# A change to a kernel

A Trainium2 kernel in raw Bass. Each change is traced through the code before it is run; then its result is given, and at the end why.

## The inputs

From the reference program:

~~~python
kernel_name = 'mk_lm_tower_d2_tok_ids768_r4_53eee7'
~~~

The reference program's inputs, by name, type and shape:

~~~text
x: int32 [16, 128]
mask_BS_i1_0: int32 [16, 128]
L0_tok_tok_table: float32 [30522, 192]
L0_tok_seg_table: float32 [2, 192]
L0_tok_pos_table: float32 [128, 192]
L0_tok_gamma: float32 [192]
L0_tok_beta: float32 [192]
L0_attn_w_norm1: float32 [192]
L0_attn_W_in: float32 [384, 192]
L0_attn_W_gate: float32 [384, 192]
L0_attn_W_xproj: float32 [128, 384]
L0_attn_W_dt: float32 [384, 96]
L0_attn_b_dt: float32 [384]
L0_attn_A_log: float32 [384, 16]
L0_attn_D_skip: float32 [384]
L0_attn_W_out: float32 [192, 384]
L0_attn_w_ffn_norm: float32 [192]
L0_attn_W_up: float32 [512, 192]
L0_attn_W_gate_ffn: float32 [512, 192]
L0_attn_W_down: float32 [192, 512]
L0_ffn_W1: float32 [8, 768, 192]
L0_ffn_b1: float32 [8, 768]
L0_ffn_W2: float32 [8, 192, 768]
L0_ffn_b2: float32 [8, 192]
L0_ffn_Wr1: float32 [192, 192]
L0_ffn_br1: float32 [192]
L0_ffn_Wr2: float32 [8, 192]
L0_ffn_br2: float32 [8]
L1_attn_c_attn_w: float32 [192, 576]
L1_attn_c_attn_b: float32 [576]
L1_attn_c_proj_w: float32 [192, 192]
L1_attn_c_proj_b: float32 [192]
L1_ffn_gate_w: float32 [16, 192]
L1_ffn_w1: float32 [16, 512, 192]
L1_ffn_w2: float32 [16, 192, 512]
L1_ffn_w3: float32 [16, 512, 192]
L1_ffn_sw1: float32 [1024, 192]
L1_ffn_sw2: float32 [192, 1024]
L1_ffn_sw3: float32 [1024, 192]
~~~

## The kernel

This version passes the check below. Parts that the changes do not touch are left out, as marked.

~~~python
import itertools
from contextlib import ExitStack
import concourse.bass as bass
from concourse import mybir
F32 = mybir.dt.float32
I32 = mybir.dt.int32
BF16 = mybir.dt.bfloat16
ACT = mybir.ActivationFunctionType
ALU = mybir.AluOpType
AXX = mybir.AxisListType.X
ds = bass.ds
P = 128
B = 16
D = 192
KH = 96
CT = 4
NCH = B // CT
CN = CT * P
NST = 16
DG = 3
FF0 = 4
E0, E1 = 8, 16
# ... lines 23 to 28 left out
def blocks_needed(experts):
    n = 2 * B * P // P + experts - 1
    return n + n % 2
NB0, NB1 = blocks_needed(E0), blocks_needed(E1)
REG = (B + 1) * P
C_ID, C_TRI, C_ONE, C_CAUSAL = 0, 128, 256, 384
C_REV = 512
# ... lines 36 to 42 stand in the diff
V_N1, V_NF, V_BR1, V_BDT, V_DSK, V_BQK, V_ALOG, V_END = 0, 2, 4, 6, 9, 12, 18, 18 + DG * NST
def tower(nc, tok, seg, tok_tab, seg_tab, pos_tab, consts, rows, cols, w_pick, w_in, w_gate, w_x, w_dt, w_out,
          w_up, w_gf, w_down, w_r1, w_r2, w_qk, w_v, w_proj, w_g, w_s1, w_s3, w_s2, e0_in, e0_out, e1_in, e1_out,
          out):
    with ExitStack() as ctx:
        def sb(name, shape, dt=F32):
            return ctx.enter_context(nc.sbuf_tensor(name, shape, dt))
# ... lines 50 to 60 stand in the diff
        row = sb("row", [P, R_END])
        col = sb("col", [P, V_END])
        pos = sb("pos", [P, D])
        pick = sb("pick", [P, K_END])
        wreg = sb("wreg", [P, 7936])
        def carve(shapes):
# ... lines 67 to 80 left out
        wr2 = sb("wr2", [KH, 2, E0])
        wg = sb("wg", [KH, 2, E1])
        ew_in_all = [sb(f"ew_in{k}", [P, 2048]) for k in range(2)]
        ew_out = [sb(f"ew_out{k}", [P, EF0 * D + EF0 + D]) for k in range(2)]
        mr = sb("mr", [P, CT, D])
        nr = sb("nr", [P, CT, D])
        xT = sb("xT", [KH, 2, CN])
        xTF_all = sb("xTF", [P, 2 * CN])
        xTF = xTF_all[0:KH, :].rearrange("p (k t) -> p k t", k=2)
        xd = xTF_all[:, 0:CN]
        l_rms = sb("l_rms", [P, CT])
        n_rstd = sb("n_rstd", [P, CT])
        n_shift = sb("n_shift", [P, CT])
        x_rms = sb("x_rms", [P, B])
        st = sb("st", [P, 2 * CT, 6])
        mv = sb("mv", [P, 2 * CT, 2])
        vv, vh, yy, tt = [sb(n, [P, 2 * CT]) for n in ("vv", "vh", "yy", "tt")]
        ti = sb("ti", [P, 2 * CT], I32)
        arena = sb("arena", [P, 24576])
        def part(n, words, parts=P):
            return arena[0:parts, n:n + words]
        def wide(n):
            return part(n * 1536, 1536).rearrange("p (g t) -> p g t", g=DG)
        zT, dtT, uT = [wide(0), wide(1)], wide(2), [wide(4), wide(5)]
        upT = [part(4608 + CN * n, CN) for n in range(2)]
        tA, yT = wide(6), wide(7)
        dec = [part(12288 + 1024 * n, 1024) for n in range(3)]
        hid = [part(15360 + 1024 * n, 1024) for n in range(3)]
        raw = [part(18432, 1024), part(19456, 1024), ew_in_all[1][:, 0:1024]]
        hc = [ew_in_all[0][:, 0:1024], ew_in_all[0][:, 1024:2048], ew_out[0][:, 0:1024], ew_out[1][:, 0:1024]]
        actT0 = part(20480, FF0 * CN).rearrange("p (f t) -> p f t", f=FF0)
# ... lines 112 to 119 stand in the diff
        sm = [part(n, H * P).rearrange("p (b a k) -> p b a k", b=4, a=3) for n in (10240, 13824)]
        pT = [part(n, H * P).rearrange("p (h q) -> p h q", h=H) for n in (11776, 15360)]
        xTS = xTF
        rden = part(13312, H)
        smax = part(13328, H)
        actT1 = part(17920, SF * CN).rearrange("p (f t) -> p f t", f=SF)
        EW = 11264
        e_in = [[w[0:KH, :] for w in ew_in_all] + [part(EW + step * x, n, KH) for x in range(2)]
                for step, n in ((2886, 1536), (2816, 2048))]
# ... lines 129 to 135 stand in the diff
        sc1 = sb("sc1", [P, B, E1])
        sc0 = sc1[:, :, 0:E0]
        hot_all = [sb(f"hot{r}", [P, B * E1]) for r in range(2)]
        row_f = sb("row_f", [P, 2, B])
        row_i = sb("row_i", [P, 2, B], I32)
# ... lines 141 to 151 stand in the diff
            return part(9216 + 256 * n, words)
        def tiles_by(words, t0, nt, ne):
            return words[:, t0 * ne:(t0 + nt) * ne].rearrange("p (t e) -> p t e", e=ne)
        ident = cst[:, C_ID:C_ID + P]
        bproj_b = row[:, R_BP:R_BP + D].rearrange("p (a d) -> p a d", a=1).broadcast_to((P, CT, D))
        s_idx, s_sm, s_wa, s_wb = sem("s_idx"), sem("s_sm"), sem("s_wa"), sem("s_wb")
        s_emb = [sem(f"s_emb{c}") for c in range(3)]
        s_ready, s_neg = sem("s_ready"), sem("s_neg")
# ... lines 160 to 165 left out
        s_raw, s_dtw = [sem(f"s_raw{k}") for k in range(3)], [sem(f"s_dtw{g}") for g in range(DG)]
# ... lines 167 to 171 left out
        s_mask, s_rank, s_row, s_dl, s_ex, s_zid, s_pos, s_gw, s_zero = [[sem(f"{n}{m}") for m in range(2)] for n in
                                                                    ("s_mask", "s_rank", "s_row", "s_dl", "s_ex", "s_zid", "s_pos", "s_gw", "s_zero")]
        s_scat = [sem(f"s_scat{m}") for m in range(2)]
# ... lines 175 to 180 left out
        s_bt, s_bx, s_bh, s_ba, s_by, s_yb = [[sem(f"{n}{m}") for m in range(2)] for n in ("s_bt", "s_bx", "s_bh", "s_ba", "s_by", "s_yb")]
        s_bg = sem("s_bg")
        s_ybf = [sem(f"s_ybf{k}") for k in range(2)]
        s_yo = [[sem(f"s_yo_{m}{k}") for k in range(2)] for m in range(2)]
        s_g = [sem(f"s_g{m}") for m in range(2)]
        t_xn, t_xnT, t_xT, t_qk, t_qkT, t_v, t_vr = [sem(n) for n in ("t_xn", "t_xnT", "t_xT", "t_qk", "t_qkT", "t_v", "t_vr")]
# ... lines 187 to 192 stand in the diff
        U_BANK, Y_BANK, W_BANKS = (0, 2), 6, (7, 5, 4)
        def place(k):
            c, n = divmod(k, PAIRS)
            g, m = divmod(n, PAIRS // DG)
            return c, g, m // 2, m % 2
        enter_at = {0: [("eturn", 0), ("eturn", 1)], 1: [("egate", 0)], 2: [("egate", 1)], 3: [("egate", 2)], 6: [("ez", 0)],
# ... lines 199 to 233 left out
        HT, HN = CT // 2, CN // 2
# ... lines 235 to 240 left out
        def _(sp):
            sp.dma_start(tok_i[:, :], tok).then_inc(s_idx, 16)
            sp.dma_start(seg_i[:, :], seg).then_inc(s_idx, 16)
            small = [(pos[:, :], pos_tab), (row[:, :], rows.broadcast_to((P, R_END))), (col[:, :], cols), (cst[:, :], consts)]
# ... lines 245 to 249 left out
            for dst, src in small:
                sp.dma_start(dst, src).then_inc(s_sm, 16)
            for dst, src in first:
                sp.dma_start(dst, src).then_inc(s_wa, 16)
            def expert_loads(m, ne, nb, t_in, t_out, n_in, n_out):
                sp.wait_ge(s_zid[m], 1)
                sp.dma_start(sorted_rows[m][ne * REG:ne * REG + P, :], zero[:, :]).then_inc(s_zero[m], 16)
                with sp.Fori(0, ne // 2) as e:
                    at = [sp.value_load(zid[0:1, ds(e * 2 + k, 1)], min_val=0, max_val=ne * REG - P) for k in range(2)]
                    for r in at:
                        sp.dma_start(sorted_rows[m][ds(r, P), :], zero[:, :]).then_inc(s_zero[m], 16)
                sp.wait_ge(s_pos[m], 1)
                with sp.Fori(0, nb // 4) as i:
                    for j in range(4):
                        e = sp.value_load(eid[0:1, ds(i * 4 + j, 1)], min_val=0, max_val=ne - 1)
                        sp.wait_ge(s_w1f[j], i + QUADS[m] + 1)
                        sp.nop(nofuse=True)
                        sp.dma_start(e_in[m][j][:, 0:n_in], t_in[ds(e, 1), :, :].rearrange("a p n -> (a p) n"))\
                          .then_inc(s_w1[j], 16)
                        sp.wait_ge(s_w2f[j], i + QUADS[m] + 1)
                        sp.nop(nofuse=True)
                        sp.dma_start(e_out[m][j][:, 0:n_out], t_out[ds(e, 1), :, :].rearrange("a p n -> (a p) n"))\
                          .then_inc(s_w2[j], 16)
            def store_dt(c, g):
                sp.wait_ge(s_dt, DG * c + g + 1)
                for r in range(4):
                    sp.dma_start(dt_rows[c][4 * g:4 * g + 4, r // 2, :, (r % 2) * CN:(r % 2 + 1) * CN],
                                 dtT[32 * r:32 * r + 32, g, :]).then_inc(s_dtw[g], 16)
            def spread_dt(k):
                c, g, i, half = place(k)
                if k % 8 == 0:
                    sp.wait_ge(s_dtw[g], 64 * (c + 1))
                if k >= 3:
                    sp.wait_ge(s_dec, 2 * (k - 2))
                sp.dma_start(raw[k % 3], dt_rows[c][4 * g + i, half:half + 1].broadcast_to((NST, 8, 2 * CN))).then_inc(s_raw[k % 3], 16)
            for g in range(DG):
                store_dt(0, g)
            for k in range(NCH * PAIRS):
                c, n = divmod(k, PAIRS)
                if c + 1 < NCH and n in (21, 22, 23):
                    store_dt(c + 1, n - 21)
                spread_dt(k)
# ... lines 292 to 299 stand in the diff
                  .then_inc(s_out, 16)
            sp.wait_ge(s_out, NCH * 16)
        @block.gpsimd
        def _(pool):
            pool.wait_ge(s_idx, 32)
            def embed(c, tiles=range(CT)):
                for t in [c * CT + j for j in tiles]:
                    pool.indirect_dma_start(h_rows[:, t, :], None, tok_tab, bass.IndirectOffsetOnAxis(tok_i[:, t:t + 1], 0))\
                        .then_inc(s_emb[min(c, 2)], 16)
                    pool.indirect_dma_start(x_rows[:, t, :], None, seg_tab, bass.IndirectOffsetOnAxis(seg_i[:, t:t + 1], 0))\
                        .then_inc(s_emb[min(c, 2)], 16)
            def spread_row(ap, n):
                return ap.rearrange("p (a d) -> p a d", a=1).broadcast_to((P, n * CT, D))
            def embed_sum(c):
                h = h_rows[:, c * CT:(c + 1) * CT, :]
                pool.tensor_tensor(h, h, x_rows[:, c * CT:(c + 1) * CT, :], ALU.add)
                pool.drain()
            def embed_pos(c):
                h = h_rows[:, c * CT:(c + 1) * CT, :]
                pool.tensor_tensor(h, h, spread_row(pos[:, :], 1), ALU.add)
                pool.drain().then_inc(s_fsum, 1)
            def embed_gamma(c):
                h = h_rows[:, c * CT:(c + 1) * CT, :]
                pool.tensor_tensor(h, h, spread_row(row[:, R_GAM:R_GAM + D], 1), ALU.mult)
                pool.drain()
            def embed_beta(c):
                h = h_rows[:, c * CT:(c + 1) * CT, :]
                pool.tensor_tensor(h, h, spread_row(row[:, R_BET:R_BET + D], 1), ALU.add)
# ... lines 328 to 337 stand in the diff
                pool.tensor_tensor(dtT[:, g, :], dtT[:, g, :], tA[:, g, :], ALU.add)
                pool.drain().then_inc(s_dt, 1)
            def gate_z(c, g):
                pool.wait_ge(s_raws, DG * (c - 1) + g + 1)
                z = zT[c % 2][:, g, :]
                pool.tensor_tensor(z, z, tA[:, g, :], ALU.mult)
                pool.drain().then_inc(s_z, 1)
            def scale_z(c, g):
                pool.tensor_tensor(uT[c % 2][:, g, :], dtT[:, g, :], zT[c % 2][:, g, :], ALU.mult).then_inc(s_u, 1)
            def add_mamba(c, x):
                rows, mine = slice(c * CT + 2 * x, c * CT + 2 * x + 2), slice(2 * x, 2 * x + 2)
                pool.wait_ge(s_mr, 2 * c + x + 1)
                pool.tensor_tensor(h_rows[:, rows, :], h_rows[:, rows, :], mr[:, mine, :], ALU.add).then_inc(s_hm, 1)
            def leave_act(c, f):
                pool.wait_ge(s_up, FF0 * c + f + 1)
                pool.tensor_tensor(actT0[:, f, :], actT0[:, f, :], upT[f % 2], ALU.mult).then_inc(s_act, 1)
            def add_scores_bias(c):
                pool.wait_ge(s_sc0, c + 1)
                sc = sc0[:, c * CT:(c + 1) * CT, :]
                pool.tensor_tensor(sc, sc, row[:, R_BR2:R_BR2 + E0].rearrange("p (a e) -> p a e", a=1).broadcast_to((P, CT, E0)),
                                   ALU.add).then_inc(s_ch, 1)
            def weigh_hidden(k):
# ... lines 360 to 365 left out
                pool.tensor_tensor(hc[k % 4].rearrange("p (x t) -> p x t", x=2), hid[k % 3].rearrange("p (x t) -> p x t", x=2),
                                   Ct[c % 2].rearrange("p (a t) -> p a t", a=1).broadcast_to((P, 2, CN)), ALU.mult)\
# ... lines 368 to 371 left out
            pool.wait_ge(s_emb[0], 2 * CT * 16)
# ... lines 373 to 377 left out
            pool.wait_ge(s_emb[1], 2 * CT * 16)
# ... lines 379 to 388 left out
            for c in range(NCH):
                for n in range(PAIRS):
                    weigh_hidden(c * PAIRS + n)
                    if c == 0:
                        if n < CT:
                            embed(3, (n,))
                        if n == 5:
                            pool.wait_ge(s_emb[2], 4 * CT * 16)
# ... lines 397 to 430 left out
                        leave_act(c - 1, (14, 15, 20, 21).index(n))
                    if c == NCH - 1:
                        if n in (12, 14):
                            leave_act(c - 1, n - 12)
                            leave_act(c - 1, n - 11)
# ... lines 436 to 476 stand in the diff
            act.activation(neg_a, col[:, V_ALOG:V_END].rearrange("p (g s) -> p g s", g=DG), ACT.Exp).then_inc(s_neg, 1)
            act.wait_ge(s_ready, 1)
            def filled(*job):
                bank, n = seats[job]
                act.wait_ge(s_wfull[bank], n + 1)
                return bank
            def enter_scale(c):
                act.wait_ge(s_rms, c + 1)
                for j in range(CT):
                    t = c * CT + j
                    act.activation(nr[:, j, :], x_rows[:, t, :], ACT.Copy, scale=x_rms[:, t:t + 1])
# ... lines 488 to 545 left out
            def leave_down(c, x):
                b = filled("ldown", c, x)
                rows = slice(c * CT + 2 * x, c * CT + 2 * x + 2)
                act.activation(h_rows[:, rows, :], ps[:, b, 0:2 * D].rearrange("p (j d) -> p j d", j=2), ACT.Copy)\
                   .then_inc(s_wfree[b], 1)
                act.drain().then_inc(s_hx, 1)
            def leave_norm(c):
                act.wait_ge(s_ln, c + 1)
                for j in range(CT):
                    t = c * CT + j
                    act.activation(x_rows[:, t, :], h_rows[:, t, :], ACT.Identity, bias=n_shift[:, j:j + 1], scale=n_rstd[:, j:j + 1])
# ... lines 557 to 565 left out
            def leave_score(c, _):
                b = filled("lscore", c, 0)
                act.activation(sc0[:, c * CT:(c + 1) * CT, :], ps[:, b, 0:CT * E0].rearrange("p (j e) -> p j e", e=E0), ACT.Copy)\
                   .then_inc(s_wfree[b], 1)
                act.drain().then_inc(s_sc0, 1)
            def decay(k):
# ... lines 572 to 574 left out
                for x in range(2):
                    j = (g * 4 + i) * 4 + 2 * half + x
                    act.wait_ge(s_raw[k % 3], 16 * (k // 3 + 1))
                    o = dec[k % 3][:, x * CN:(x + 1) * CN].rearrange("p (b t) -> p b t", b=CT)
                    t = raw[k % 3][:, x * CN:(x + 1) * CN].rearrange("p (b t) -> p b t", b=CT)
# ... lines 580 to 638 left out
            def route_exp(m, ne):
                act.wait_ge(s_dl[m], 1)
                act.activation(rb(3, B), rb(2, B), ACT.Exp)
                if m:
                    act.activation(rb(5, B * ne), rb(4, B * ne), ACT.Exp)
                act.drain().then_inc(s_ex[m], 1)
            def load_row(m, ne, b, k, turn):
                act.wait_ge(s_xbf[k], turn)
                act.nop(nofuse=True)
                r = act.value_load(rid[0:1, b], min_val=0, max_val=ne * REG)
                act.dma_start(xb[k], sorted_rows[m][ds(r, P), :]).then_inc(s_xb[k], 16)
            def first_rows(m, ne):
                act.wait_ge(s_pos[m], 1)
                act.wait_ge(s_zero[m], (ne + 1) * 16)
                act.wait_ge(s_scat[m], 2 * B * 16)
                for k in range(2):
                    load_row(m, ne, slice(k, k + 1), k, HALVES[m] + 1)
            route_exp(0, E0)
            first_rows(0, E0)
            def relu_quad(i, more):
                for j in range(4):
                    k, w = j % 2, e_out[0][j]
                    if k == 0 and (more or j == 0):
                        for n in range(2):
                            load_row(0, E0, ds(i * 4 + j + 2 + n, 1), n, i * 2 + j // 2 + 2)
# ... lines 664 to 669 left out
            with act.Fori(0, NB0 // 4 - 1) as i:
                relu_quad(i, True)
            relu_quad(NB0 // 4 - 1, False)
# ... lines 673 to 700 left out
            with act.Fori(1, NCH) as i:
# ... lines 702 to 704 left out
            route_exp(1, E1)
            for f in range(3, SF):
                shared_silu(NCH - 1, f, last_banks)
            first_rows(1, E1)
            def silu_pair(i, more):
                if more:
                    for k in range(2):
                        load_row(1, E1, ds(i * 2 + 2 + k, 1), k, i + HALVES[1] + 2)
# ... lines 713 to 720 left out
        def _(pe):
# ... lines 722 to 861 left out
            pe.wait_ge(s_ready, 1)
# ... lines 863 to 938 left out
            def expert_blocks(m, nb, fg, gated):
                if m == 0:
                    for k in range(2):
                        pe.sem_inc(s_xbf[k], 1)
                    for j in range(4):
                        pe.sem_inc(s_w1f[j], 1)
                        pe.sem_inc(s_w2f[j], 1)
# ... lines 946 to 1000 left out
            def attention_chunk(i, first, final):
# ... lines 1002 to 1076 left out
                if final:
                    pe.wait_ge(t_act, (i - 1) * SF + SF)
                    route_ranks(1, E1, 1, (NCH - 1) * CT, 0)
# ... lines 1080 to 1084 left out
                for j in range(CT):
                    last = accumulate(ps[:, 6, j * E1:(j + 1) * E1], [(xTS[:, k, j * P:(j + 1) * P], wg[:, k, :]) for k in range(2)])
# ... lines 1087 to 1091 left out
            with pe.Fori(1, NCH - 1) as i:
# ... lines 1093 to 1100 left out
            route_ranks(1, E1, 2, CT, 6)
            route_totals(1, E1, 7)
# ... lines 1103 to 1109 left out
            expert_blocks(1, NB1, EF1, True)
        @block.vector
        def _(ve):
            def rstd(out, n, eps, rms):
                v, h, y, t = vv[:, 0:n], vh[:, 0:n], yy[:, 0:n], tt[:, 0:n]
                if rms:
                    ve.tensor_tensor(t, mv[:, 0:n, 0], mv[:, 0:n, 0], ALU.mult)
                    ve.drain()
                    ve.scalar_tensor_tensor(out=v, in0=t, scalar=eps, in1=mv[:, 0:n, 1], op0=ALU.add, op1=ALU.add)
                else:
                    ve.tensor_scalar(v, mv[:, 0:n, 1], eps, None, ALU.add)
                ve.drain()
                ve.tensor_scalar(ti[:, 0:n], v.bitcast(I32), 1, None, ALU.logical_shift_right)
                ve.tensor_scalar(h, v, -0.5, None, ALU.mult)
                ve.drain()
                ve.tensor_scalar(y.bitcast(I32), ti[:, 0:n], -1.0, float(0x5f3759df), ALU.mult, ALU.add)
                for step in range(3):
                    ve.drain()
                    ve.tensor_tensor(t, y, y, ALU.mult)
                    ve.drain()
                    ve.tensor_tensor(t, t, h, ALU.mult)
                    ve.drain()
                    ve.scalar_tensor_tensor(out=out if step == 2 else y, in0=t, scalar=1.5, in1=y, op0=ALU.add, op1=ALU.mult)
# ... lines 1133 to 1140 left out
            def norm(dst, src, eps, rms=False, n=CT):
                moments(src, n)
                rstd(yy[:, 0:n], n, eps, rms)
                for j in range(n):
                    if rms:
                        ve.tensor_scalar(dst[:, j, :], src[:, j, :], yy[:, j:j + 1], None, ALU.mult)
                    else:
                        ve.tensor_scalar(dst[:, j, :], src[:, j, :], mv[:, j, 0:1], yy[:, j:j + 1], ALU.subtract, ALU.mult)
# ... lines 1149 to 1152 left out
            ve.memset(zero[:, :], 0.0)
# ... lines 1154 to 1157 left out
            for g in range(DG):
                ve.tensor_scalar(diag_d[:, g, :], ident, col[:, V_DSK + g:V_DSK + g + 1], None, ALU.mult)
# ... lines 1160 to 1165 left out
            def embed_rows(c, n):
                ve.wait_ge(s_femb, c + n)
                x = x_rows[:, c * CT:(c + n) * CT, :]
# ... lines 1169 to 1171 left out
                ve.tensor_tensor(tt[:, 0:m], yy[:, 0:m], yy[:, 0:m], ALU.mult)
                ve.drain()
                ve.tensor_tensor(mv[:, 0:m, 1], tt[:, 0:m], mv[:, 0:m, 1], ALU.mult)
# ... lines 1175 to 1182 left out
            def leave_norm(c):
# ... lines 1184 to 1186 left out
                ve.scalar_tensor_tensor(out=n_shift[:, :], in0=mv[:, 0:CT, 0], scalar=-1.0, in1=n_rstd[:, :], op0=ALU.mult, op1=ALU.mult)
                ve.drain().then_inc(s_ln, 1)
            def route_picks(m, ne, t0, nt):
                sc = sc1[:, t0:t0 + nt, 0:ne]
                hot = [tiles_by(h[:, :], t0, nt, ne) for h in hot_all]
                tmp, rest, before = [tiles_by(rt(n), 0, nt, ne) for n in (0, 3, 2)]
                both = tiles_by(rt(1), 0, nt, ne)
                key = rt(4, nt)
                rev = cst[:, C_REV:C_REV + ne].rearrange("p (a e) -> p a e", a=1).broadcast_to((P, nt, ne))
                def per_tile(ap):
                    return ap.rearrange("p (t a) -> p t a", a=1).broadcast_to((P, nt, ne))
                for r, scores in ((0, sc), (1, rest)):
                    top = best[:, r, t0:t0 + nt]
                    ve.tensor_reduce(top, scores, AXX, ALU.max)
# ... lines 1201 to 1203 left out
                    ve.tensor_tensor(tmp, tmp, rev, ALU.mult)
                    ve.drain()
                    ve.tensor_reduce(key, tmp, AXX, ALU.max)
# ... lines 1207 to 1209 left out
                    if r == 0:
                        ve.scalar_tensor_tensor(out=rest, in0=hot[0], scalar=NEG, in1=sc, op0=ALU.mult, op1=ALU.add)
                        ve.drain()
                ve.tensor_tensor(both, hot[0], hot[1], ALU.add)
                ve.tensor_copy(before[:, 0, :], seen_all[:, 0:ne])
                ve.drain()
                for t in range(nt):
                    after = before[:, t + 1, :] if t + 1 < nt else seen_all[:, 0:ne]
                    ve.tensor_tensor(after, before[:, t, :], both[:, t, :], ALU.add)
                    ve.drain()
                ve.drain().then_inc(s_mask[m], 1)
            def route_places(m, ne, n, t0, nt, bank, seat_free=None):
                ve.wait_ge(s_rank[m], n)
                where = tiles_by(rt(0), 0, nt, ne)
                first = cst[:, C_REG:C_REG + ne].rearrange("p (a e) -> p a e", a=1).broadcast_to((P, nt, ne))
                ve.tensor_tensor(where, ps[:, bank, 0:nt * ne].rearrange("p (t e) -> p t e", e=ne), first, ALU.add)
# ... lines 1226 to 1229 left out
                for r in range(2):
                    ve.tensor_tensor(tiles_by(rt(3 + r), 0, nt, ne), where, tiles_by(hot_all[r][:, :], t0, nt, ne), ALU.mult)
                ve.drain()
                for r in range(2):
                    ve.tensor_reduce(row_f[:, r, t0:t0 + nt], tiles_by(rt(3 + r), 0, nt, ne), AXX, ALU.add)
                ve.drain()
                ve.tensor_copy(row_i[:, :, t0:t0 + nt], row_f[:, :, t0:t0 + nt])
# ... lines 1237 to 1243 stand in the diff
                ve.tensor_tensor(over, total.rearrange("p (e a) -> p e a", a=1).broadcast_to((P, ne, B)),
                                 cst[:, C_THR:C_THR + B].rearrange("p (a t) -> p a t", a=1).broadcast_to((P, ne, B)), ALU.is_gt)
                ve.tensor_tensor(zid[:, 0:ne], total[0:1, :], cst[0:1, C_REG:C_REG + ne], ALU.add)
                ve.drain().then_inc(s_zid[m], 1)
                ve.tensor_reduce(blocks, over, AXX, ALU.add)
                ve.drain()
                ve.tensor_tensor_scan(last, cst[:, C_ONE:C_ONE + ne], blocks, 0.0, ALU.mult, ALU.add)
                ve.drain()
                past, theirs = [arena[0:1, n:n + nb * ne].rearrange("p (b e) -> p b e", e=ne) for n in (15360, 16384)]
                num, done = [arena[0:1, n:n + nb] for n in (17408, 17472)]
                block = cst[0:1, C_BLK:C_BLK + nb]
                ve.tensor_tensor(past, last[0:1, :].rearrange("p (a e) -> p a e", a=1).broadcast_to((1, nb, ne)),
                                 block.rearrange("p (b a) -> p b a", a=1).broadcast_to((1, nb, ne)), ALU.is_le)
                ve.drain()
                ve.tensor_tensor(theirs, past, blocks[0:1, :].rearrange("p (a e) -> p a e", a=1).broadcast_to((1, nb, ne)), ALU.mult)
                ve.tensor_reduce(num, past, AXX, ALU.add)
                ve.drain()
                ve.tensor_reduce(done, theirs, AXX, ALU.add)
                ve.tensor_scalar(eid[:, 0:nb], num, float(ne - 1), None, ALU.min)
                ve.drain()
                ve.tensor_tensor(done, block, done, ALU.subtract)
                ve.tensor_scalar(num, num, float(REG), None, ALU.mult)
                ve.drain()
                ve.scalar_tensor_tensor(out=num, in0=done, scalar=float(P), in1=num, op0=ALU.mult, op1=ALU.add)
# ... lines 1268 to 1287 stand in the diff
                if m:
                    ve.tensor_tensor(tiles_by(rb(4), 0, B, ne), sc1[:, :, :],
                                     first.rearrange("p (t a) -> p t a", a=1).broadcast_to((P, B, ne)), ALU.subtract)
                ve.drain().then_inc(s_dl[m], 1)
                ve.wait_ge(s_ex[m], 1)
                if m:
                    ve.tensor_reduce(rb(6, B), tiles_by(rb(5), 0, B, ne), AXX, ALU.add)
                else:
                    ve.tensor_scalar(rb(6, B), rb(3, B), 1.0, None, ALU.add)
                ve.drain()
                ve.reciprocal(gate_w[:, 0, :], rb(6, B))
                ve.drain()
                ve.tensor_tensor(gate_w[:, 1, :], gate_w[:, 0, :], rb(3, B), ALU.mult)
                ve.drain().then_inc(s_gw[m], 1)
            def scan_pair(k):
# ... lines 1303 to 1307 left out
                ve.tensor_tensor(bx, bx, Bt[c % 2].rearrange("p (a t) -> p a t", a=1).broadcast_to((P, 2, CN)), ALU.mult)
# ... lines 1309 to 1312 left out
                ve.tensor_tensor_scan(hid[k % 3], dec[k % 3], bx.rearrange("p x t -> p (x t)"), 0.0, ALU.mult, ALU.add)\
# ... lines 1314 to 1317 left out
            ve.tensor_scalar(neg_a, neg_a, -1.0, None, ALU.mult)
            ve.drain().then_inc(s_ready, 1)
            for g in range(DG):
# ... lines 1321 to 1323 left out
                ve.tensor_tensor(zT[0][:, g, :], ps[:, bank, :], tA[:, g, :], ALU.mult).then_inc(s_wfree[bank], 1)
# ... lines 1325 to 1327 left out
            for k in range(NCH * PAIRS):
# ... lines 1329 to 1340 left out
                if c == NCH - 1:
                    if n == 10:
                        ve.wait_ge(s_ch, 2)
                        route_picks(0, E0, 0, 2 * CT)
                    if n == 13:
                        bank = seats["rank", c - 1, 1][0]
                        route_places(0, E0, 1, 0, 2 * CT, bank, s_wfree[bank])
# ... lines 1348 to 1351 left out
            def half_rows(x):
                ve.wait_ge(h_op, x + 1)
                rows, mine = half_tiles(x)
                ve.tensor_tensor(mr[:, mine, :], x_rows[:, rows, :], ps[:, 4 * x, 0:HT * D].rearrange("p (j d) -> p j d", j=HT), ALU.add)
# ... lines 1356 to 1358 left out
                ve.tensor_tensor(h_rows[:, rows, :], h_rows[:, rows, :], mr[:, mine, :], ALU.add)
            def half_xT(x):
                ve.wait_ge(h_hfT, x + 1)
                for k in range(2):
                    ve.tensor_scalar(xT[:, k, half_cols(x)], ps[0:KH, 4 * x + 1, k * HN:(k + 1) * HN],
                                     col[0:KH, V_NF + k:V_NF + k + 1], None, ALU.mult)
                ve.drain().then_inc(s_fT, 1)
            def half_act(x, f):
                ve.wait_ge(s_sl, (LAST + x) * FF0 + f + 1)
                o = actT0[:, f, half_cols(x)]
                ve.tensor_tensor(o, o, ps[:, 4 * x + 2 + f % 2, 0:HN], ALU.mult).then_inc(s_act, 1)
            def half_norm(x):
                ve.wait_ge(h_dn, x + 1)
                rows, mine = half_tiles(x)
                ve.tensor_tensor(h_rows[:, rows, :], h_rows[:, rows, :], ps[:, 4 * x, 0:HT * D].rearrange("p (j d) -> p j d", j=HT), ALU.add)
                ve.drain()
                norm(x_rows[:, rows, :], h_rows[:, rows, :], LN_EPS, n=HT)
# ... lines 1376 to 1380 left out
            def half_scores(x):
                ve.wait_ge(h_sc, x + 1)
                rows, mine = half_tiles(x)
                ve.tensor_tensor(sc0[:, rows, :], ps[:, 4 * x + 3, 0:HT * E0].rearrange("p (j e) -> p j e", e=E0),
                                 row[:, R_BR2:R_BR2 + E0].rearrange("p (a e) -> p a e", a=1).broadcast_to((P, HT, E0)), ALU.add)
                ve.drain().then_inc(s_ch, 1)
            ve.wait_ge(s_ch, LAST)
            route_picks(0, E0, 2 * CT, CT)
            half_rows(0)
            half_xT(0)
            route_places(0, E0, 2, 2 * CT, CT, 6)
# ... lines 1392 to 1407 left out
            route_picks(0, E0, 3 * CT, CT)
            route_places(0, E0, 3, 3 * CT, CT, 6)
            route_blocks(0, E0, 4, NB0, 5)
            route_weights(0, E0)
            def expert_rows_out(m, nb, gated):
                if m == 0:
                    for k in range(2):
                        ve.sem_inc(s_ybf[k], 1)
                def turn(i, h):
                    for k in range(2):
# ... lines 1418 to 1423 stand in the diff
                        for k in range(2):
                            ve.wait_ge(s_bg, i * 4 + 2 * h + k + 1)
                            ve.tensor_tensor(hbT[k][:, 0:EF1, :], hbT[k][:, 0:EF1, :],
                                             ps[:, 2 + 2 * k, :].rearrange("p (f t) -> p f t", f=EF1), ALU.mult)
                            ve.drain().then_inc(s_ba[m], 1)
                    if h == 0:
                        turn(i, 1)
                    elif more:
                        turn(i + 1, 0)
                    for k in range(2):
# ... lines 1434 to 1439 stand in the diff
                            last = ve.tensor_tensor(yb[k], ps[:, 5 + k, 0:D], e_out[0][j][:, EF0 * D + EF0:EF0 * D + EF0 + D], ALU.add)
                        last.then_inc(s_yb[m], 1)
                        ve.drain().then_inc(s_w2f[j], 1)
                turn(0, 0)
                with ve.Fori(0, nb // 4 - 1) as i:
                    pair(i, 0, True)
                    pair(i, 1, True)
                pair(nb // 4 - 1, 0, True)
                pair(nb // 4 - 1, 1, False)
# ... lines 1449 to 1459 stand in the diff
            ve.memset(vr[:, :, :, HD:HD + 1], 1.0)
            def joined(i):
                ve.wait_ge(s_ready, i + 2)
                hr = lambda j: h_rows[:, ds(i * CT + j, 1), :]
                add_experts(0, hr, hr, i * CT)
                norm(ar, h_rows[:, ds(i * CT, CT), :], LN_EPS)
                ve.drain().then_inc(t_xn, 1)
            def shared_mul(i, f, banks):
                ve.wait_ge(t_u, i * SF + f + 1)
                ve.wait_ge(t_sl, i * SF + f + 1)
                ve.tensor_tensor(actT1[:, f, :], actT1[:, f, :], ps[:, banks[f][1], :], ALU.mult).then_inc(t_act, 1)
            def shared_rows(i, bank):
                ve.wait_ge(t_dn, i + 1)
                h = h_rows[:, ds(i * CT, CT), :].rearrange("p (b j) d -> p b j d", b=2)
                ve.tensor_tensor(h, h, rows_of(bank), ALU.add)
                ve.drain().then_inc(t_ch, 1)
            def attention_chunk(i, first, more):
                chunk = h_rows[:, ds(i * CT, CT), :]
# ... lines 1478 to 1483 left out
                ve.tensor_tensor(chunk, chunk, bproj_b, ALU.add)
                if more:
                    joined(i + 1)
                else:
                    route_picks(1, E1, 0, (NCH - 1) * CT)
                ve.wait_ge(t_v, i + 1)
                for b in range(2):
                    ve.tensor_tensor(vr[:, 2 * b:2 * b + 2, :, 0:HD],
                                     ps[:, b, 0:2 * D].rearrange("p (t h d) -> p t h d", t=2, h=H),
                                     row[:, R_BV:R_BV + D].rearrange("p (a h d) -> p a h d", a=1, h=H).broadcast_to((P, 2, H, HD)),
                                     ALU.add)
# ... lines 1495 to 1497 left out
                def masked(t):
# ... lines 1499 to 1501 left out
                    ve.tensor_tensor(sm[t % 2], ps[:, 2:6, 0:3 * P].rearrange("p b (a k) -> p b a k", a=3), causal, ALU.add)
                    ve.drain().then_inc(t_ms, 1)
                    ve.tensor_reduce(smax.rearrange("p (b a) -> p b a", b=4), sm[t % 2], AXX, ALU.max)
                    ve.drain()
                    ve.tensor_tensor(sm[t % 2], sm[t % 2], smax.rearrange("p (b a k) -> p b a k", b=4, k=1)
                                     .broadcast_to((P, 4, 3, P)), ALU.subtract)
                    ve.drain().then_inc(t_sm, 1)
                def over_sums(t):
# ... lines 1510 to 1513 left out
                    ve.tensor_tensor(nr[:, t, :].rearrange("p (h d) -> p h d", h=H), o[:, :, 0:HD],
                                     rden.rearrange("p (h a) -> p h a", a=1).broadcast_to((P, H, HD)), ALU.mult)
# ... lines 1516 to 1529 left out
                rows = chunk.rearrange("p (b j) d -> p b j d", b=2)
                ve.tensor_tensor(rows, rows, rows_of(4), ALU.add)
# ... lines 1532 to 1534 left out
                ve.tensor_copy(x_rows[:, ds(i * CT, CT), :], nr[:, :, :])
                if not first:
                    shared_rows(i - 1, 2)
                if not more:
                    route_places(1, E1, 1, 0, (NCH - 1) * CT, 0)
# ... lines 1540 to 1543 left out
                ve.tensor_copy(sc1[:, ds(i * CT, CT), :], ps[:, 6, 0:CT * E1].rearrange("p (j e) -> p j e", e=E1))
                ve.drain().then_inc(t_rsr, 1)
            ve.memset(seen_all[:, :], 0.0)
            joined(0)
            attention_chunk(0, True, True)
            with ve.Fori(1, NCH - 1) as i:
                attention_chunk(i, False, True)
            attention_chunk(NCH - 1, False, False)
            route_picks(1, E1, (NCH - 1) * CT, CT)
            for f in range(3):
                shared_mul(NCH - 1, f, last_banks)
            route_places(1, E1, 2, (NCH - 1) * CT, CT, 6)
            route_blocks(1, E1, 3, NB1, 7)
            route_weights(1, E1)
# ... lines 1558 to 1560 left out
            expert_rows_out(1, NB1, True)
            with ve.Fori(0, NCH) as i:
                ve.wait_ge(s_ready, i + NCH + 2)
                hr = lambda j: h_rows[:, ds(i * CT + j, 1), :]
                add_experts(1, hr, hr, i * CT)
                ve.drain().then_inc(s_fin, 1)
def kernel(**inputs):
    import numpy as np
# ... lines 1569 to 1571 left out
    a = {k: np.asarray(v) for k, v in inputs.items()}
# ... lines 1573 to 1576 left out
    def columns(v, p):
        o = np.zeros((P, v.size // p), v.dtype)
        o[:p] = v.reshape(-1, p).T
        return o
    c = np.zeros((P, C_END), np.float32)
    i = np.arange(P)
    c[:, C_ID:C_ID + P] = i[:, None] == i
    c[:, C_TRI:C_TRI + P] = i[:, None] < i
    c[:, C_ONE:C_ONE + P] = 1
    c[:, C_CAUSAL:C_CAUSAL + P] = np.where(i[:, None] >= i, 0, NEG)
    c[:, C_REV:C_REV + 16] = 16 - np.arange(16)
# ... lines 1588 to 1593 stand in the diff
        w_pick[:, K_SUM + 32 * n:K_SUM + 32 * n + 32] = 8 * n + i[:, None] % 8 == np.arange(32)
    for n in range(2):
        w_pick[KH:, K_BC + n * P:K_BC + (n + 1) * P] = np.arange(32)[:, None] == NST * n + i // 8
    rows = np.concatenate([a["L0_tok_gamma"], a["L0_tok_beta"], a["L1_attn_c_attn_b"][2 * D:], a["L1_attn_c_proj_b"],
                           a["L0_ffn_br2"]])[None]
    def strips(w):
        o = np.zeros((w.shape[0], H, 32), w.dtype)
# ... lines 1601 to 1603 left out
    bqk = np.concatenate([strips(ba[:, :D]), strips(ba[:, D:2 * D])], 1)[0]
    cols = np.concatenate([columns(a["L0_attn_w_norm1"], KH), columns(a["L0_attn_w_ffn_norm"], KH),
# ... lines 1606 to 1608 left out
    e0_in = np.stack([halves(w.T).reshape(KH, -1) for w in a["L0_ffn_W1"]])
    e0_out = np.stack([np.concatenate([groups(w2.T).reshape(P, -1), columns(b1, P), np.broadcast_to(b2, (P, D))], 1)
                       for w2, b1, b2 in zip(a["L0_ffn_W2"], a["L0_ffn_b1"], a["L0_ffn_b2"])])
    e1_in = np.stack([np.concatenate([halves(w1.T).reshape(KH, -1), halves(w3.T).reshape(KH, -1)], 1)
                      for w1, w3 in zip(a["L1_ffn_w1"], a["L1_ffn_w3"])])
    e1_out = np.stack([groups(w2.T).reshape(P, -1) for w2 in a["L1_ffn_w2"]])
    named = dict(
        tok=a["x"].T, seg=a["mask_BS_i1_0"].T, tok_tab=a["L0_tok_tok_table"], seg_tab=a["L0_tok_seg_table"],
        pos_tab=a["L0_tok_pos_table"], consts=c, rows=rows, cols=cols, w_pick=w_pick,
# ... lines 1618 to 1621 left out
        w_qk=halves(np.concatenate([strips(wa[:, :D]), strips(wa[:, D:2 * D])], 1)), w_v=halves(wa[:, 2 * D:]),
# ... lines 1623 to 1625 left out
    named = {k: np.ascontiguousarray(v) for k, v in named.items()}
    nc = bacc.Bacc("TRN2", target_bir_lowering=False, num_devices=1)
    args = [nc.dram_tensor("in_" + k, v.shape, _mybir.dt.from_np(v.dtype), kind="ExternalInput").ap() for k, v in named.items()]
    out = nc.dram_tensor("out_0", (B, P, D), F32, kind="ExternalOutput").ap()
# ... lines 1630 to 1632 left out
~~~

## The check

Each version is built for the chip and then run in the instruction-level simulator with its race detector on. The run must end, and the outputs must be finite and agree with the reference within bounds. A version can fail by a data race, a semaphore race, a deadlock, NaN or inf, wrong values, a read of memory that it has not written, or a refusal by the build. The simulator fills memory that was never written with NaN and refuses most reads of bytes that still belong to an earlier tile. The race detector takes semaphore waits and drains, with what follows from them, as order. Queue order serves between TensorE's matmuls and transposes, except in the row-tile case below; on another engine it does not order a compute instruction's write after an earlier compute instruction's read, whatever the distance. It also counts as data races, when nothing orders them, two engines on one PSUM bank and 32-partition quadrant, reads included; two matmuls from different row tiles of one tiling mode into one bank and quadrant; and two Pool instructions in which different Q7 cores both read or both write the same 16 partitions, the cores being counted from each operand's start partition. A wait on an engine's compute instruction covers its earlier compute instructions. Most reads of SBUF or PSUM bytes last written under another tensor's name are refused, padding included.

## Change 1, to the kernel above

~~~diff
--- before.py
+++ after.py
@@ -36,7 +36,8 @@
 C_THR = C_REV + 16
 C_BLK = C_THR + 16
 C_REG = C_BLK + NB1
-C_END = C_REG + E1
+C_TOK = C_REG + E1
+C_END = C_TOK + B
 PAIRS = 2 * DG * P // 32
 K_U, K_SUM, K_BC, K_END = 0, 4 * P, 5 * P, 7 * P
 R_GAM, R_BET, R_BV, R_BP, R_BR2, R_END = 0, D, 2 * D, 3 * D, 4 * D, 4 * D + E0
@@ -50,11 +51,12 @@
         def sem(name):
             return ctx.enter_context(nc.semaphore(name))
         ps = ctx.enter_context(nc.psum_tensor("ps", [P, 8, 512], F32))
-        sorted_rows = [nc.dram_tensor(f"sorted{n}", (ne * REG + P, D), F32, kind="Internal").ap() for n, ne in ((0, E0), (1, E1))]
+        sorted_rows = [nc.dram_tensor(f"sorted{n}", (ne * REG + P, D + 1), F32, kind="Internal").ap() for n, ne in ((0, E0), (1, E1))]
         dt_rows = [nc.dram_tensor(f"dt{c}", (DG * 4, 2, 8, 2 * CN), F32, kind="Internal").ap() for c in range(NCH)]
-        expert_rows = [nc.dram_tensor(f"expert{n}", (nb * P, D), F32, kind="Internal").ap() for n, nb in ((0, NB0), (1, NB1))]
+        token_rows = [nc.dram_tensor(f"token{n}", (2 * B * P + 1, D), F32, kind="Internal").ap() for n in range(2)]
         h_rows = sb("h_rows", [P, B, D])
-        x_rows = sb("x_rows", [P, B, D])
+        x_all = sb("x_all", [P, B, D + 1])
+        x_rows = x_all[:, :, 0:D]
         tok_i = sb("tok_i", [P, B], I32)
         seg_i = sb("seg_i", [P, B], I32)
         cst = sb("cst", [P, C_END])
@@ -112,8 +114,7 @@
         hr = actT0[0:KH, 0:2, :]
         Bt = [part(22528 + 1024 * n, CN) for n in range(2)]
         Ct = [part(23040 + 1024 * n, CN) for n in range(2)]
-        g1 = part(0, B * D).rearrange("p (t d) -> p t d", t=B)
-        g2 = part(B * D, B * D).rearrange("p (t d) -> p t d", t=B)
+        both = part(0, 2 * B * D).rearrange("p (t w) -> p t w", t=B)
         ar = mr
         qkT = part(6144, 6 * CN).rearrange("p (f t) -> p f t", f=6)
         vr = part(9216, CT * H * (HD + 1)).rearrange("p (t h d) -> p t h d", t=CT, h=H)
@@ -129,7 +130,7 @@
         e_out = [[w[:, :] for w in ew_out] + [part(EW + step * x + n, step - n) for x in range(2)]
                  for step, n in ((2886, 1536), (2816, 2048))]
         QUADS, HALVES = (0, NB0 // 4), (0, NB0 // 2)
-        xb = [part(6144 + 256 * k, D) for k in range(2)]
+        xb = [part(6144 + 256 * k, D + 1) for k in range(2)]
         xbT = [part(6656 + 256 * k, 2 * P, KH).rearrange("p (k t) -> p k t", k=2) for k in range(2)]
         hbT = [part(7168 + 768 * k, EF0 * P).rearrange("p (f t) -> p f t", f=EF0) for k in range(2)]
         yb = [part(8704 + 256 * k, D) for k in range(2)]
@@ -141,11 +142,12 @@
         seen_all = sb("seen", [P, E1])
         best = sb("best", [P, 2, B])
         gate_w = sb("gate_w", [P, 2, B])
-        pos_i = sb("pos_i", [P, 2, B], I32)
+        ids = [sb(f"ids{k}", [P, 1]) for k in range(4)]
+        ids_i = [sb(f"ids_i{k}", [P, 1], I32) for k in range(2)]
         eid = sb("eid", [1, NB1], I32)
         rid = sb("rid", [1, NB1], I32)
         zid = sb("zid", [1, E1], I32)
-        zero = sb("zero", [P, D])
+        zero = sb("zero", [P, D + 1])
         def rt(n, words=192):
             return ew_in_all[1][:, 1024 + 192 * n:1024 + 192 * n + words]
         def rb(n, words=256):
@@ -187,6 +189,7 @@
         t_s, t_ms, t_sm, t_p, t_pt, t_pT, t_o, t_or = [sem(n) for n in ("t_s", "t_ms", "t_sm", "t_p", "t_pt", "t_pT", "t_o", "t_or")]
         t_oT, t_oTs, t_pr, t_fn, t_fnT, t_fT = [sem(n) for n in ("t_oT", "t_oTs", "t_pr", "t_fn", "t_fnT", "t_fT")]
         t_rs, t_rsr, t_g, t_u, t_sl, t_act, t_dn, t_ch = [sem(n) for n in ("t_rs", "t_rsr", "t_g", "t_u", "t_sl", "t_act", "t_dn", "t_ch")]
+        s_chunk, CHUNK_AT = s_emb + [s_idx], (128, 128, 256, 32)
         s_fin, s_out = sem("s_fin"), sem("s_out")
         ctx.enter_context(nc.allow_non_contiguous_dma("small vectors"))
         block = ctx.enter_context(nc.Block())
@@ -292,8 +295,20 @@
             sp.wait_ge(s_ch, NCH + 1)
             for dst, src in later:
                 sp.dma_start(dst, src).then_inc(s_wb, 16)
+            def token_loads(m, nb):
+                for k in range(2):
+                    sp.wait_ge(s_yo[m][k], 16 * (nb // 2))
+                for c in range(NCH):
+                    rows = token_rows[m][1 + 2 * c * CN:1 + 2 * (c + 1) * CN, :]
+                    sp.dma_start(both[:, c * CT:(c + 1) * CT, :].rearrange("p t (r d) -> p t r d", r=2),
+                                 rows.rearrange("(t p r) d -> p t r d", p=P, r=2)).then_inc(s_chunk[c], 16)
+                for c in range(NCH):
+                    sp.wait_ge(s_chunk[c], CHUNK_AT[c] + 16 * (m + 1))
+                    sp.sem_inc(s_ready, 1)
             expert_loads(0, E0, NB0, e0_in, e0_out, 2 * EF0 * P, EF0 * D + EF0 + D)
+            token_loads(0, NB0)
             expert_loads(1, E1, NB1, e1_in, e1_out, 4 * EF1 * P, EF1 * D)
+            token_loads(1, NB1)
             for c in range(NCH):
                 sp.wait_ge(s_fin, c + 1)
                 sp.dma_start(out[c * CT:(c + 1) * CT].rearrange("t p d -> p t d"), h_rows[:, c * CT:(c + 1) * CT, :])\
@@ -328,10 +343,14 @@
                 pool.drain().then_inc(s_femb, 1)
             def scatter(m, n, t0, nt):
                 pool.wait_ge(s_row[m], n)
-                for t in range(t0, t0 + nt):
-                    for r in range(2):
+                for r in range(2):
+                    pool.tensor_scalar(x_all[:, t0:t0 + nt, D:D + 1], cst[:, C_TOK + t0:C_TOK + t0 + nt].rearrange("p (t a) -> p t a", a=1),
+                                       float(r + 1), None, ALU.add)
+                    pool.drain()
+                    for t in range(t0, t0 + nt):
                         pool.indirect_dma_start(sorted_rows[m], bass.IndirectOffsetOnAxis(row_i[:, r, t:t + 1], 0),
-                                                x_rows[:, t, :], None).then_inc(s_scat[m], 16)
+                                                x_all[:, t, :], None).then_inc(s_scat[m], 16)
+                    pool.wait_ge(s_scat[m], (2 * t0 + (r + 1) * nt) * 16)
             def add_steps(c, g):
                 if g == 0:
                     pool.wait_ge(s_sp, c + 1)
@@ -436,41 +455,22 @@
                         if n == 22:
                             add_scores_bias(c - 1)
             def store_blocks(m, nb):
-                def issue(b, k, count):
+                def issue(k, count):
                     pool.wait_ge(s_yb[m], count)
-                    pool.nop(nofuse=True)
-                    pool.dma_start(expert_rows[m][ds(b * P, P), :], yb[k]).then_inc(s_yo[m][k], 16)
+                    pool.indirect_dma_start(token_rows[m], bass.IndirectOffsetOnAxis(ids_i[k][:, 0:1], 0), yb[k], None)\
+                        .then_inc(s_yo[m][k], 16)
                 def release(k, count):
                     pool.wait_ge(s_yo[m][k], count)
-                    pool.nop(nofuse=True)
                     pool.drain().then_inc(s_ybf[k], 1)
-                issue(0, 0, 1)
-                with pool.Fori(0, nb // 2 - 1) as i:
-                    issue(i * 2 + 1, 1, i * 2 + 2)
-                    release(0, i * 16 + 16)
-                    issue(i * 2 + 2, 0, i * 2 + 3)
-                    release(1, i * 16 + 16)
-                issue(nb - 1, 1, nb)
-                release(0, 16 * (nb // 2))
-                release(1, 16 * (nb // 2))
-            def gather(m):
-                pool.wait_ge(s_gw[m], 1)
-                def joined(c):
-                    pool.wait_ge(s_g[c % 2], (2 * m + c // 2 + 1) * 2 * CT * 16)
-                    pool.sem_inc(s_ready, 1)
-                for c in range(NCH):
-                    for n in range(2 * CT):
-                        t, r = c * CT + n // 2, n % 2
-                        pool.indirect_dma_start((g1, g2)[r][:, t, :], None, expert_rows[m],
-                                                bass.IndirectOffsetOnAxis(pos_i[:, r, t:t + 1], 0)).then_inc(s_g[c % 2], 16)
-                        if c and n == 2:
-                            joined(c - 1)
-                joined(NCH - 1)
+                for i in range(nb // 2):
+                    for k in range(2):
+                        issue(k, i * 2 + k + 1)
+                    for k in range(2):
+                        release(k, i * 16 + 16)
             for m, nb, parts in ((0, NB0, ((1, 0, 8), (2, 8, 4), (3, 12, 4))), (1, NB1, ((1, 0, 12), (2, 12, 4)))):
                 for n, t0, nt in parts:
                     scatter(m, n, t0, nt)
                 store_blocks(m, nb)
-                gather(m)
         @block.scalar
         def _(act):
             act.wait_ge(s_sm, 4 * 16)
@@ -1237,7 +1237,7 @@
                 ve.drain().then_inc(s_row[m], 1)
             def route_blocks(m, ne, n, nb, bank):
                 ve.wait_ge(s_rank[m], n)
-                total, blocks, last, shift = rb(0, ne), rb(3, ne), rb(4, ne), rb(5, ne)
+                total, blocks, last = rb(0, ne), rb(3, ne), rb(4, ne)
                 over = rb(6, ne * B).rearrange("p (e t) -> p e t", e=ne)
                 ve.tensor_copy(total, ps[:, bank, 0:ne])
                 ve.drain()
@@ -1268,20 +1268,6 @@
                 ve.drain()
                 ve.tensor_scalar(rid[:, 0:nb], num, float(ne * REG), None, ALU.min)
                 ve.drain().then_inc(s_pos[m], 1)
-                ve.tensor_tensor(shift, last, blocks, ALU.subtract)
-                ve.drain()
-                ve.scalar_tensor_tensor(out=shift, in0=shift, scalar=float(P), in1=cst[:, C_REG:C_REG + ne],
-                                        op0=ALU.mult, op1=ALU.subtract)
-                ve.drain()
-                moved = tiles_by(rb(6), 0, B, ne)
-                for r in range(2):
-                    ve.tensor_tensor(moved, tiles_by(hot_all[r][:, :], 0, B, ne),
-                                     shift.rearrange("p (a e) -> p a e", a=1).broadcast_to((P, B, ne)), ALU.mult)
-                    ve.drain()
-                    ve.tensor_reduce(rb(7, B), moved, AXX, ALU.add)
-                    ve.drain()
-                    ve.tensor_tensor(pos_i[:, r, :], rb(7, B), row_f[:, r, :], ALU.add)
-                    ve.drain()
             def route_weights(m, ne):
                 first, second = best[:, 0, :], best[:, 1, :]
                 ve.tensor_tensor(rb(2, B), second, first, ALU.subtract)
@@ -1418,6 +1404,7 @@
                         ve.wait_ge(s_bt[m], i * 4 + 2 * h + k + 1)
                         ve.tensor_copy(xbT[k], ps[0:KH, 7 * k, 0:2 * P].rearrange("p (c t) -> p c t", c=2))\
                             .then_inc(s_bx[m], 1)
+                        ve.tensor_copy(ids[2 * h + k][:, :], xb[k][:, D:D + 1])
                         ve.drain().then_inc(s_xbf[k], 1)
                 def pair(i, h, more):
                     if gated:
@@ -1434,6 +1421,7 @@
                         j = 2 * h + k
                         ve.wait_ge(s_by[m], i * 4 + j + 1)
                         ve.wait_ge(s_ybf[k], i * 2 + HALVES[m] + h + 1)
+                        ve.tensor_copy(ids_i[k][:, :], ids[j][:, :])
                         if gated:
                             last = ve.tensor_copy(yb[k], ps[:, 5 + k, 0:D])
                         else:
@@ -1449,11 +1437,11 @@
             expert_rows_out(0, NB0, False)
             def add_experts(m, dst, src, t0):
                 for j in range(CT):
-                    ve.scalar_tensor_tensor(out=dst(j), in0=g1[:, ds(t0 + j, 1), :], scalar=gate_w[:, 0, ds(t0 + j, 1)],
+                    ve.scalar_tensor_tensor(out=dst(j), in0=both[:, ds(t0 + j, 1), 0:D], scalar=gate_w[:, 0, ds(t0 + j, 1)],
                                             in1=src(j), op0=ALU.mult, op1=ALU.add)
                 ve.drain()
                 for j in range(CT):
-                    ve.scalar_tensor_tensor(out=dst(j), in0=g2[:, ds(t0 + j, 1), :], scalar=gate_w[:, 1, ds(t0 + j, 1)],
+                    ve.scalar_tensor_tensor(out=dst(j), in0=both[:, ds(t0 + j, 1), D:2 * D], scalar=gate_w[:, 1, ds(t0 + j, 1)],
                                             in1=dst(j), op0=ALU.mult, op1=ALU.add)
                 ve.drain()
             causal = cst[:, C_CAUSAL:C_CAUSAL + P].rearrange("p (a b k) -> p a b k", a=1, b=1).broadcast_to((P, 4, 3, P))
@@ -1588,6 +1576,7 @@
     c[:, C_THR:C_THR + B] = P * np.arange(B)
     c[:, C_BLK:C_BLK + NB1] = np.arange(NB1)
     c[:, C_REG:C_REG + E1] = REG * np.arange(E1)
+    c[:, C_TOK:C_TOK + B] = 2 * (P * np.arange(B)[None] + i[:, None])
     w_pick = np.zeros((P, K_END), np.float32)
     for n in range(4):
         w_pick[:, K_U + n * P:K_U + (n + 1) * P] = i[:, None] % 32 == 8 * n + i % 8
~~~

### Trace

1. The hunks, in order.
 - Constants: `C_TOK` adds B columns to `cst`, so `C_END` becomes 624.
 - Buffers: `sorted_rows` widens to D+1. `expert_rows` becomes `token_rows` with 4097 rows. `x_all` is [P,16,193] and `x_rows` is a view of it.
 - `both` replaces `g1` and `g2` over arena words 0 to 6143.
 - `xb` and `zero` widen to 193. `pos_i` goes; four `ids` and two `ids_i` arrive.
 - `s_chunk` reuses `s_emb` and `s_idx`.
 - SP gains `token_loads`. Pool `scatter` writes the id column and waits. `store_blocks` scatters indirectly and is unrolled; `gather` goes.
 - VectorE drops the `pos_i` arithmetic and copies ids in `turn` and `pair`. `add_experts` reads `both`. The host fills `C_TOK`.

2. Do the ids and the loads agree? The host writes 2*(128t+p), and Pool adds r+1. The first id is 1 (t=0, p=0, r=0); the last is 2*(1920+127)+2 = 4096, inside 4097 rows. The load for c reads from 1+1024c and splits "(t p r) d", so offset (128t+p)*2+r matches id-1. `both` has w = 384, with r=0 in 0:D and r=1 in D:2D, as `add_experts` reads. Values up to 4096 are exact in fp32.

3. Is every row written before it is read? Each token has two picks, so ids 1 to 4096 each occur once. The tail of a region is covered by the 128 rows of `zero` at `total + REG*e`, and surplus blocks read row `ne*REG`, also zeroed. `zero` is memset over all 193 columns, so padding carries id 0. Row 0 is never loaded. The rows are read whole only by `load_row`, after `s_zero` and `s_scat`.

4. Pool `scatter`: does the second write of column D run under the DMAs reading the first? For m=0, n=1, r=0, eight DMAs give 128, and the wait is (0+8)*16 = 128. For r=1 it is 256. For n=2 (t0=8, nt=4) the waits are 320 and 384; n=3 ends at 512 = `2 * B * 16`. For m=1 they are 192, 384, 448, 512. Every wait needs all increments issued so far, so no partial count passes. `pool.drain()` stands between the write and the DMA. `tensor_scalar` has SBUF operands starting at partition 0, legal for Pool. `cst` was read by VectorE before `s_row`. VectorE's layer-1 writes cover only `x_all` columns 0 to 191, and they follow `joined`, hence follow all layer-0 stores.

5. The view `x_rows` has row stride 193. The printed uses keep t and d apart: `x_rows[:, t, :]`, `x_rows[:, rows, :]`, `x_rows[:, ds(i * CT, CT), :]`. A merged use would sit in omitted lines.

6. `ids` on VectorE. `turn(i,h)` waits `s_bt`, which follows the PE reading `xb`, which follows its DMA. It copies column D to `ids[2h+k]`, and the drain carrying `s_xbf` follows, so no reload overtakes the read. `pair(i,h)` reads `ids[j]`, j = 2h+k. For i=0: `turn(0,0)` writes ids 0 and 1; `pair(0,0)` first runs `turn(0,1)`, writing 2 and 3, then reads 0 and 1. `pair(0,1)` runs `turn(1,0)`, overwriting 0 and 1. Is that write after read ordered? `ve.drain().then_inc(s_w2f[j], 1)` ends each reading trip, so yes. In the last pair `more` is False and nothing is overwritten.

7. `ids_i[k]` and `yb[k]`. The copy precedes `last.then_inc(s_yb[m], 1)`, whose wait covers earlier VectorE work. Reuse waits `s_ybf[k]` at `i*2 + HALVES[m] + h + 1`. For m=0 the values are 1 to 20, with one initial credit and twenty releases. For m=1 they begin at 21, the credit left over. Pool issues k=0 at count 1, k=1 at count 2, then releases at 16. VectorE needs no release between those two, so no cycle forms. The last m=1 trip issues at 47 and 48 and releases at 384.

8. SP. `token_loads(0)` waits for `s_yo` 320 on both parities; Pool reaches that without SP, since expert weights for every block were issued before. `expert_loads(1)` comes after, but layer-1 routing needs only `s_ready` from `token_loads(0)`. `CHUNK_AT` is 128, 128, 256, 32: eight, eight and sixteen embedding DMAs, and two index loads. Adding 16 and 32 gives one load per layer. The old waits on these semaphores are long past. `s_ready` reaches 1+4 and 1+8, as `i + 2` and `i + NCH + 2` require.

9. Does `both` overwrite live data? Arena 0 to 6143 held zT, dtT and upT; the chain s_yo, s_yb, VectorE, s_by, PE places their users earlier. The second load follows VectorE's layer-0 `add_experts`, ahead of its m=1 `s_yb` increments. `qkT`, `xb` and the rest begin at 6144. `xb` takes 193 of its 256 words.

10. Removed code: `s_gw` loses its waiter, but `gate_w` is read by VectorE itself after a drain. `s_pos` is still signalled by a drain, and `route_weights` follows it.

11. Space. The printed tensors total: h_rows and x_all 24640; token indices 128; cst 2496; row, col, pos, pick 7720; wreg 31744; wr2, wg 192; ew 27184; mr, nr 6144; xT, xTF 8192; norm scratch 528; arena 98304; sc1 and hot 3072; row_f, row_i 256; seen, best, gate_w 320; ids 24; eid, rid, zid 448; zero 772. The sum is 212164 bytes, against 208 KiB = 212992, the Trainium skill's page on SBUF giving about that as usable. The net change is 64+64+24+4-128 = 28 bytes, or about 220 if each tensor is rounded to 32 bytes. Lines 67 to 80 are left out, so the total cannot be completed; the growth is small.

12. The indirect store. Padding rows all carry id 0. Blocks 38 and 39 of m=0 form one pair; at most 39 blocks are used, so block 39 is all padding, and other pairs usually hold padding as well. `issue(0, ...)` and `issue(1, ...)` go out with only `s_yb` waits between, so two DMAs can write row 0 together. The Trainium skill's DMA page says nothing orders two DMAs but the completion semaphore, and that with repeated indices in one plain scatter one writer's data stays. No load touches row 0, so the values cannot be harmed. As a data race it is a real unordered write pair. Whether it is counted turns on whether the detector follows rows chosen by index data, which the stated rules do not settle.

13. Weighing. Counts, ids, waits and the SBUF hazards all close. The riskiest access is the store to row 0 of `token_rows`. Its values are shielded by the load starting at row 1, but its order is not established, so a data race is the leading way to fail, with tight SBUF space behind it. The forecast is a narrow pass.

Verdict before the run: it passes the check (chance of passing: 54 in 100).

### Result

The version failed with a data race.

~~~text
RaceCondition: Single-core race (core 0)
WRITE(token0) without proper synchronization with prior op WRITE(token0) that updates s_yo_00 to 16, but this WRITE only waited on s_yo_00 >= 0. Both are SDMA packets (numbered per (queue, engine) ring, over the whole run, in the order their producers registered them): prior is packets on SWDGE queue 0 (qPoolDynamic) engines 2,3,4,5,6,7,8,9,10,11,12,13,14,15 (#64 on engine 0); current is packets on SWDGE queue 0 (qPoolDynamic) engines 0,1,2,3,4,5,6,7,8,9,10,11,12,13,14,15 (#65 on engine 0): the two DMAs spray these bytes over their engines differently (or the simulator does not know which engi [cut]
Prior Instruction I-1380 :  PL DMACopy out=[dt.float32@token0_set:[[192, 4097], [1, 192]]] in=[dt.float32@arena_set+8704:[[24576, 128], [1, 192]], dt.int32@ids_i0_set:[[1, 128], [1, 1]], R[Pool_last_index_1378]] queue=qPoolDynamic mode=Copy oob_is_err=True cce_op=AluOpType.bypass single_packet=False ant_dge_precooked=False  update:S[s_yo_00]+=16
Current Instruction I-1384 :  PL DMACopy out=[dt.float32@token0_set:[[192, 4097], [1, 192]]] in=[dt.float32@arena_set+8960:[[24576, 128], [1, 192]], dt.int32@ids_i1_set:[[1, 128], [1, 1]], R[Pool_last_index_1382]] queue=qPoolDynamic mode=Copy oob_is_err=True cce_op=AluOpType.bypass single_packet=False ant_dge_precooked=False  update:S[s_yo_01]+=16
~~~

## Trying a fix

Step 12 found it: I-1380 is `issue(0, 1)`, the store that takes `s_yo_00` to 16, and I-1384 is `issue(1, 2)`, which waited on it for 0 only. Both write row 0 of `token0`. A repair can put each store's completion before the next store, in both layers.

~~~diff
--- before.py
+++ after.py
@@ -466,5 +466,4 @@
                     for k in range(2):
                         issue(k, i * 2 + k + 1)
-                    for k in range(2):
                         release(k, i * 16 + 16)
             for m, nb, parts in ((0, NB0, ((1, 0, 8), (2, 8, 4), (3, 12, 4))), (1, NB1, ((1, 0, 12), (2, 12, 4)))):
~~~

Every indirect store is now followed by a wait for all 16 of its increments, so no two stores to row 0 overlap. The counts stay as they were, and each release comes no later in the order, so no cycle forms. No space is added. What remains is padding ids repeated inside one store, which the message does not accuse, and the token loads and reused semaphores that the run had not reached. Chance of passing: 82 in 100.

The patched version stopped with an error in the simulator.

~~~text
RuntimeError: Attempt to update semaphore #104 s_emb0 but it's being used by a software dma
~~~

### A second try, on top of the first

The first fault is gone: the new message names no `token0` race, and one that it hid now shows. Pool's embedding gathers increment `s_emb0` by software DMA, and `token_loads` has SP increment it too, through `s_chunk[0]`; the message refuses such an update. The fault is set off by `s_chunk, CHUNK_AT = s_emb + [s_idx], (128, 128, 256, 32)`; entries 1 and 2 repeat it. A repair can supply semaphores that only SP's DMAs increment. `s_idx` is one. The three `s_dtw` are others: `store_dt` adds four times 16 to each, over four chunks 256, and SP waits for 256 in `spread_dt` before any token load. Reusing them needs no new semaphore and clears all three entries. That no left-out line uses `s_dtw` otherwise is likely.

~~~diff
--- before.py
+++ after.py
@@ -190,5 +190,5 @@
         t_oT, t_oTs, t_pr, t_fn, t_fnT, t_fT = [sem(n) for n in ("t_oT", "t_oTs", "t_pr", "t_fn", "t_fnT", "t_fT")]
         t_rs, t_rsr, t_g, t_u, t_sl, t_act, t_dn, t_ch = [sem(n) for n in ("t_rs", "t_rsr", "t_g", "t_u", "t_sl", "t_act", "t_dn", "t_ch")]
-        s_chunk, CHUNK_AT = s_emb + [s_idx], (128, 128, 256, 32)
+        s_chunk, CHUNK_AT = s_dtw + [s_idx], (256, 256, 256, 32)
         s_fin, s_out = sem("s_fin"), sem("s_out")
         ctx.enter_context(nc.allow_non_contiguous_dma("small vectors"))
~~~

All four chunk semaphores are now raised by SP's DMAs alone, and SP has waited for the full 256 on each `s_dtw` before it reuses them. The waits become 272 and 288, each counting one load per layer, so no partial count passes. No space or semaphore is added. The risk left is in what no run has reached: the token loads themselves, layer 1, and any left-out use of `s_dtw`. Chance of passing: 84 in 100.

The patched version passed the check.

The run confirms both patches together. The patched version was not run on a chip. The stores are really ordered, and their overlap within a pair is given up. Padding ids still repeat inside a store. The second patch gives chunk loads SP-only semaphores, resting on a guess about `s_dtw` in left-out lines. "The waits become 272 and 288" holds for `s_dtw`; `s_idx` has 48 and 64. "Token loads themselves" had been reached: the first one stopped the run.

## Why change 1 failed

Two rules decide the case. First, by the check and the Trainium skill's DMA page, a completion semaphore is what orders the writes of two DMAs; the waits on `s_yb` speak of VectorE's work and not of the partner store. Before the change each store had its own `ds(b * P, P)` rows, so none was needed. A chip's outputs would not be harmed by that race: the loads begin at row 1, so the contested row is never read.

Second, the simulator lets no other kind of update touch a semaphore that a software DMA uses. `s_chunk` handed SP's loads the semaphores of `embed`, whose gathers Pool issues. That the old counts were complete, as step 8 argued, does not help, for the rule goes by who updates and not by the value. Before the change, in the printed lines, Pool alone raised `s_emb`, and `gather` used `s_g`, again with Pool's DMAs. Of the four entries of `s_chunk`, `s_idx` was sound, since SP's own loads raised it.

The trace in hindsight. Step 12 reached the first fault: "two DMAs can write row 0 together". It then left open "Whether it is counted turns on whether the detector follows rows chosen by index data", and step 13 turned that doubt into a narrow pass. The kernel before the change could narrow it: `scatter` put many indirect stores to one `sorted_rows` tensor in flight without a wait between them, and that kernel passed. Whole-tensor overlap was therefore not counted, and a row that two stores name was the thing to fear. That old pass could not show whether such a row is counted, since its stores shared none; the run shows that it is. The check makes no exception for unread bytes.

Step 12 put its certain example at blocks 38 and 39; the reported pair is the first one, since `s_yo_00` goes to 16. Its bound of 39 used blocks recounts correctly: 32 + 8 - 1.

Step 8 missed the second fault. It counted the embedding DMAs behind `CHUNK_AT` rightly and asked whether the old waits were past, but not which kind of DMA had raised each semaphore.

The counts of step 7, 20 turns then 21 onward and 384 at the end, also hold.

To carry over. When a store becomes an indirect scatter with a junk row for padding, check whether two scatters in flight can both name that row: a row that nobody reads still counts as a data race in this check. When a semaphore is reused, check who raised it as well as its count: one that is still, as the message puts it, "being used by a software dma" cannot serve SP's DMAs, and a complete count does not change that.
